# A change to a kernel

A Trainium2 kernel in Tile for eight cores. Each change is traced through the code before it is run; then its result is given, and at the end why.

## The inputs

From the reference program:

~~~python
kernel_name = 'mk_decoder_postln_d1_seqx_r4_730def'
~~~

The reference program's inputs, by name, type and shape, before any split over the cores:

~~~text
x: bfloat16 [4, 512, 256]
ctx_768: bfloat16 [4, 1601, 192]
L0_attn_Wq: bfloat16 [256, 256]
L0_attn_Wk: bfloat16 [256, 256]
L0_attn_Wv: bfloat16 [256, 256]
L0_attn_Wo: bfloat16 [256, 256]
L0_attn_gamma: bfloat16 [16]
L0_attn_beta: bfloat16 [16]
L0_xattn_Wq: bfloat16 [256, 512]
L0_xattn_Wk: bfloat16 [192, 512]
L0_xattn_Wv: bfloat16 [192, 512]
L0_xattn_Wo: bfloat16 [512, 256]
L0_xattn_bo: bfloat16 [256]
L0_ffn_gate_w: bfloat16 [8, 256]
L0_ffn_w1: bfloat16 [8, 512, 256]
L0_ffn_w2: bfloat16 [8, 256, 512]
L0_ffn_w3: bfloat16 [8, 512, 256]
~~~

## The kernel

This version passes the check below. Parts that the changes do not touch are left out, as marked.

~~~python
import concourse.bass as bass
import concourse.tile as tile
from concourse import mybir
from concourse.kernels.custom_comms.mesh import tile_mesh_allgather_device
BF = mybir.dt.bfloat16
F16 = mybir.dt.float16
F32 = mybir.dt.float32
AF = mybir.ActivationFunctionType
ALU = mybir.AluOpType
AX = mybir.AxisListType
L = 1601
NKT = 13
LAT = {"PE": {"PE": 0.0, "ACT": 0.26, "DVE": 0.22, "POOL": 0.2},
       "ACT": {"PE": 0.2, "ACT": 0.12, "DVE": 0.15, "POOL": 0.15},
       "DVE": {"PE": 0.12, "ACT": 0.15, "DVE": 0.13, "POOL": 0.16},
       "POOL": {"PE": 0.12, "ACT": 0.15, "DVE": 0.13, "POOL": 0.12}}
class Buf:
    def __init__(self, pool):
        self.pool, self.users, self.tile, self.idx = pool, [], None, None
    def __getitem__(self, k):
        return self.tile[k]
class Op:
    pass
class Sched:
    def __init__(self, pools):
        self.pools, self.ops = pools, []
        self.wr, self.rd = {}, {}
    def buf(self, pool):
        return Buf(pool)
    cur = 0.0
    def op(self, eng, fn, r=(), w=(), bufs=(), ready=0.0, bias=0.0):
        o = Op()
        o.w = list(w)
        o.eng, o.fn, o.ready, o.bias = eng, fn, ready, bias + self.cur
        o.deps, o.bufs, o.i = set(), list(bufs), len(self.ops)
        for n in r:
            o.deps.update(self.wr.get(n, ()))
        for n in w:
            o.deps.update(self.rd.get(n, ()))
            o.deps.update(self.wr.get(n, ()))
        for n in r:
            self.rd.setdefault(n, set()).add(o.i)
        for n in w:
            if n.startswith("+"):
                self.wr.setdefault(n, set()).add(o.i)
            else:
                self.wr[n], self.rd[n] = {o.i}, set()
        for b in bufs:
            b.users.append(o.i)
        o.deps.discard(o.i)
        self.ops.append(o)
        return o
    def run(self, slack=0.2):
# ... lines 54 to 59 left out
        for o in reversed(ops):
            rank[o.i] = min(d for _, d in o.eng) + max([rank[s] + 0.18 for s in succ[o.i]], default=0.0)
        free = {"ALL": 0.0, "PE": 0.0, "ACT": 0.0, "DVE": 0.0, "POOL": 0.0}
        end, on, done = {}, {}, set()
        queue = {}
# ... lines 65 to 67 left out
        while todo:
            cand = []
            for i in todo:
                o = ops[i]
                if not o.deps <= done:
                    continue
                t0, ok = o.ready, True
                for b in o.bufs:
                    if b.idx is None:
# ... lines 77 to 89 left out
                for e, d in o.eng:
                    if e == "ALL":
                        t = max([t0, free["PE"], free["ACT"], free["DVE"], free["POOL"]] + [end[x] + 0.25 for x in o.deps])
                    else:
                        t = max([t0, free[e]] + [end[x] + LAT[on[x]][e] for x in o.deps])
                    if best is None or t + d < best[0] + best[2]:
                        best = (t, e, d)
                cand.append((best[0], best[1], best[2], i))
            if not cand:
# ... lines 99 to 101 left out
                print({p: [(b.idx, [ops[u].w for u in b.users if u not in done]) for b in q[-3:]] for p, q in queue.items()})
            tm, e, _, _ = min(cand, key=lambda c: (c[0], -(rank[c[3]] + ops[c[3]].bias)))
            t, e, d, i = max((c for c in cand if c[1] == e and c[0] <= tm + slack),
                             key=lambda c: (rank[c[3]] + ops[c[3]].bias, -c[3]))
# ... lines 106 to 108 left out
            o.start, o.e = t, e
            end[i], on[i] = t + d, ("PE" if e == "ALL" else e)
            for f in (("PE", "ACT", "DVE", "POOL") if e == "ALL" else (e,)):
                free[f] = t + d
            for b in o.bufs:
                if b.idx is None:
                    p = phys.get(b.pool, b.pool)
                    b.idx = len(queue.setdefault(p, []))
                    queue[p].append(b)
            todo.discard(i)
            done.add(i)
            order.append(o)
        for o in order:
            for b in o.bufs:
                if b.tile is None:
                    b.tile = self.pools[b.pool][1]()
            o.fn(o.e)
        return max(end.values())
BIAS = (0, 0, 0, 10, 15, -5, 15, 15, 0, 5, 0)
SLACK = 0.02
DEN_LO = 1e-25
DEN_HI = 1e30
def input_shard_spec():
    return {
        "x": (("core_a", "core_b"), None, None),
        "ctx_768": (("core_a", "core_b"), None, None),
    }
def kernel(tc, ins, outs):
    nc = tc.nc
    out = outs[0]
    x = ins["x"][0]
    ctx = ins["ctx_768"][0]
    with (
        tc.sbuf_pool(name="const", bufs=1) as cp,
        tc.sbuf_pool(name="work", bufs=2) as wp,
        tc.psum_pool(name="pav", bufs=2) as pav,
        tc.psum_pool(name="psl", bufs=2) as psl,
        tc.psum_pool(name="pmm", bufs=2) as pmm,
    ):
        pools = {
            "S": (2, lambda: psl.tile([128, 2, 512], F32, name="s")),
            "M": (2, lambda: pmm.tile([128, 512], F32, name="m")),
            "H": (2, lambda: pmm.tile([128, 1024], F16, name="m")),
            "AV": (2, lambda: pav.tile([128, 512], F32, name="av")),
            "p2": (6, lambda: wp.tile([128, 2, 512], BF, name="p2", bufs=6)),
            "th": (3, lambda: wp.tile([128, 512], F32, name="th", bufs=3)),
            "u": (3, lambda: wp.tile([128, 512], F32, name="u", bufs=3)),
            "g": (3, lambda: wp.tile([128, 4, 128], BF, name="g", bufs=3)),
            "gh": (4, lambda: wp.tile([128, 4, 128], BF, name="gh", bufs=4)),
            "r": (3, lambda: wp.tile([128, 256], F32, name="r", bufs=3)),
# ... lines 159 to 161 left out
        ident = cp.tile([128, 128], F16, name="ident")
# ... lines 163 to 165 left out
        cen = cp.tile([128, 8, 16], F16, name="cen")
# ... lines 167 to 172 left out
        wqkv = cp.tile([128, 3, 2, 256], BF, name="wqkv")
        xT = cp.tile([128, 2, 512], BF, name="xT")
        gb = cp.tile([2, 4, 32], BF, name="gb")
# ... lines 176 to 178 left out
        nc.sync.dma_start(out=wqkv[:, 1], in_=wsrc[1])
        nc.sync.dma_start(out=xT[:], in_=x, transpose=True)
        ctxa = cp.tile([128, 1, 1616], BF, name="ctxa")
        ctxb = cp.tile([128, 1, 1616], BF, name="ctxb")
        nc.vector.memset(ctxa[:, :, 1600:1616], 0.0)
        nc.vector.memset(ctxb[:, :, 1600:1616], 0.0)
        nc.sync.dma_start(out=ctxa[:, :, 0:1600], in_=ctx[0:1600, 0:128], transpose=True)
        nc.sync.dma_start(out=ctxb[:, :, 0:1600], in_=ctx[0:1600, 64:192], transpose=True)
        nc.sync.dma_start(out=wqkv[:, 2], in_=wsrc[2])
        woT = cp.tile([128, 2, 256], BF, name="woT")
        nc.sync.dma_start(out=woT[:], in_=ins["L0_attn_Wo"][:], transpose=True)
        w1T = cp.tile([128, 8, 2, 512], BF, name="w1T")
        w3T = cp.tile([128, 8, 2, 512], BF, name="w3T")
        w2T = cp.tile([128, 8, 4, 256], BF, name="w2T")
        for e in range(8):
            nc.sync.dma_start(out=w1T[:, e], in_=ins["L0_ffn_w1"][e], transpose=True)
            nc.sync.dma_start(out=w3T[:, e], in_=ins["L0_ffn_w3"][e], transpose=True)
            nc.sync.dma_start(out=w2T[:, e], in_=ins["L0_ffn_w2"][e], transpose=True)
        wk2 = cp.tile([128, 2, 512], BF, name="wk2")
        wv2 = cp.tile([128, 2, 512], BF, name="wv2")
# ... lines 199 to 216 left out
        xo = cp.tile([128, 2, 256], BF, name="xo")
# ... lines 218 to 220 left out
        wq2 = cp.tile([128, 2, 512], BF, name="wq2")
        nc.gpsimd.dma_start(out=wq2[:], in_=ins["L0_xattn_Wq"].rearrange("(c p) n -> p c n", p=128))
        wo2 = cp.tile([128, 4, 256], BF, name="wo2")
        nc.gpsimd.dma_start(out=wo2[:], in_=ins["L0_xattn_Wo"].rearrange("(c p) n -> p c n", p=128))
        bo = cp.tile([128, 256], BF, name="bo")
        nc.gpsimd.dma_start(out=bo[:], in_=ins["L0_xattn_bo"][:].partition_broadcast(128))
        gwn = cp.tile([8, 256], BF, name="gwn")
        nc.gpsimd.dma_start(out=gwn[:], in_=ins["L0_ffn_gate_w"][:])
        masks = cp.tile([128, 2, 64], F16, name="masks")
# ... lines 230 to 233 left out
        mask = cp.tile([128, 64], F16, name="mask")
        nc.vector.tensor_copy(out=mask[:], in_=masks[:, bass.ds(h_dve, 1)].rearrange("p o f -> p (o f)"))
        eps5 = cp.tile([128, 1], F32, name="eps5")
        nc.vector.memset(eps5[:], 1e-5)
        mhalf = cp.tile([128, 1], F32, name="mhalf")
        nc.vector.memset(mhalf[:], -0.5)
        ones32 = cp.tile([128, 128], F32, name="ones32")
        nc.vector.memset(ones32[:], 1.0 / 256)
        knp = cp.tile([128, 4, 16, 32], F16, name="knp")
        qnp = cp.tile([128, 2, 16, 32], F16, name="qnp")
        nc.vector.memset(knp[:, :, :, 16:32], 0.0)
        nc.vector.memset(qnp[:, :, :, 16:32], 0.0)
        v1 = cp.tile([128, 4, 16, 17], F16, name="v1")
        nc.vector.memset(v1[:, :, :, 16:17], 1.0)
        v2 = cp.tile([128, NKT, 8, 65], BF, name="v2")
        nc.gpsimd.memset(v2[:, :, :, 64:65], 1.0)
        zer = cp.tile([128, 512], BF, name="zer")
        nc.vector.memset(zer[:], 0.0)
        pA = [cp.tile([128, 2, 2, 256], F16, name=f"pA{i}") for i in range(4)]
        for t in pA:
            nc.gpsimd.memset(t[:, :, :, 0:64], 0.0)
        def acc_mm(o, lhsT, rhs):
            nc.tensor.matmul(o, lhsT=lhsT, rhs=rhs, start=False, stop=True, skip_group_check=True)
        PE = lambda d: [("PE", d)]
        ACT = lambda d: [("ACT", d)]
        DVE = lambda d: [("DVE", d)]
        POOL = lambda d: [("POOL", d)]
        def copy(e, out, in_):
            if e == "ACT":
                nc.scalar.copy(out=out, in_=in_)
            elif e == "DVE":
                nc.vector.tensor_copy(out=out, in_=in_)
            else:
                nc.gpsimd.tensor_copy(out=out, in_=in_)
        def eng(e):
            return nc.vector if e == "DVE" else nc.gpsimd
        def evac(n, out, in_, r=(), w=(), bufs=(), bias=0.0):
            op([("ACT", n * 0.000833 + 0.06), ("DVE", n * 0.00104 + 0.06)], lambda e: copy(e, out(), in_()), r, w, bufs, bias=bias)
        def transposes(pt, src, n, r, w, b, off=0):
            def f(e):
                for c in range(n):
                    nc.tensor.transpose(pt[:, off + 128 * c:off + 128 * c + 128], src[:, 128 * c:128 * c + 128], ident[:])
            op(PE(0.066 * n), f, r, w, [b])
        wkT = cp.tile([128, 2, 256], F16, name="wkT")
        wvT = cp.tile([128, 2, 256], F16, name="wvT")
        wqT = cp.tile([128, 2, 256], F16, name="wqT")
        nc.scalar.preload_act_table_set("natural_log_exp_and_others")
        cenf = cen[:].rearrange("p a b -> p (a b)")
        def wprep(i, rhs, dst, nm, ready):
            b = Buf("M")
            def f(e):
                for dc in range(2):
                    for oc in range(2):
                        nc.tensor.matmul(b[:, 256 * dc + 128 * oc:256 * dc + 128 * oc + 128],
                                         lhsT=wqkv[:, i, oc, 128 * dc:128 * dc + 128],
                                         rhs=rhs, start=(oc + dc == 0), stop=True, skip_group_check=True)
            op(PE(0.27), f, [], ["p" + nm], [b], ready=ready)
            evac(512, lambda: dst[:], lambda: b[:].rearrange("p (a b) -> p a b", a=2), ["p" + nm], [nm], [b])
# ... lines 292 to 294 left out
        gbT = cp.tile([128, 2], F32, name="gbT")
        epc = cp.tile([128, 1], F32, name="epc")
        g0 = cp.tile([128, 2], F32, name="g0")
        g2 = cp.tile([128, 2], F32, name="g2")
        csq = cp.tile([128, 1], F32, name="csq")
        bg = Buf("M")
        op(PE(0.05), lambda e: nc.tensor.matmul(bg[:, 0:2], lhsT=gb[:].rearrange("p a b -> p (a b)"), rhs=ident[0:2, 0:2],
                                                start=True, stop=True), [], ["pg"], [bg], ready=6.5)
        op(DVE(0.07), lambda e: nc.vector.tensor_copy(out=g0[:], in_=bg[:, 0:2]), ["pg"], ["g0"], [bg])
        op(DVE(0.07), lambda e: nc.vector.tensor_tensor(out=g2[:], in0=g0[:], in1=g0[:], op=ALU.mult), ["g0"], ["g2"])
        op(DVE(0.07), lambda e: nc.vector.scalar_tensor_tensor(out=g2[:, 0:1], in0=g2[:, 0:1], scalar=16.0, in1=g2[:, 1:2],
                                                               op0=ALU.mult, op1=ALU.add), ["g2"], ["g2"])
        op(PE(0.3), lambda e: nc.tensor.matmul(bg[:, 4:5], lhsT=ones32[:], rhs=g2[:, 0:1], start=True, stop=True,
                                               skip_group_check=True), ["g2"], ["pg2"], [bg])
        op(DVE(0.07), lambda e: nc.vector.tensor_scalar(out=csq[:], in0=bg[:, 4:5], scalar1=1e-20, scalar2=None, op0=ALU.max),
           ["pg2"], ["csq"], [bg])
# ... lines 311 to 316 left out
        kT = cp.tile([128, 4, 512], F16, name="kT")
        qT = cp.tile([128, 4, 256], F16, name="qT")
        def feat(tag, b, ps3, dst, dstT):
            sq = Buf("th")
            ssq = cp.tile([128, 32], F32, name="ssq" + tag)
            rs = cp.tile([128, 32], F32, name="rs" + tag)
# ... lines 323 to 327 left out
            def lnexp(e):
                nc.scalar.activation(out=rs[:], in_=ssq[:], func=AF.Ln, scale=1.0 / 16, bias=eps5[:])
                nc.scalar.activation(out=rs[:], in_=rs[:], func=AF.Exp, scale=-0.5)
# ... lines 331 to 338 left out
            for i in range(2):
                def tr(e, i=i):
                    for g in range(4):
                        nc.tensor.transpose(ptv()[:, g, i], dst[:, i, 4 * g:4 * g + 4].rearrange("p a f -> p (a f)"), ident[:])
                op(PE(0.27), tr, [f"n{tag}{i}"], [f"t{tag}{i}"], [h])
            def ev(e):
                i_ = ptv().rearrange("p g n t -> p g (n t)")
                if e == "DVE":
                    nc.vector.tensor_scalar(out=dstT, in0=i_, scalar1=gbT[:, 0:1], scalar2=gbT[:, 1:2], op0=ALU.mult, op1=ALU.add)
                else:
                    nc.scalar.activation(out=dstT, in_=i_, func=AF.Identity, scale=gbT[:, 0:1], bias=gbT[:, 1:2])
            op([("DVE", 0.72), ("ACT", 1.1)], ev, [f"t{tag}0", f"t{tag}1", "gbT"], ["T" + tag], [h])
        def qproj():
            b = Buf("M")
            def f(e):
                for blk in range(2):
                    for dc in range(2):
                        nc.tensor.matmul(b[:, 256 * blk:256 * blk + 256],
                                         lhsT=xT[:, dc, bass.ds(h_pe + 256 * blk, 128, step=2)],
                                         rhs=wqT[:, dc], start=(dc == 0 and blk == 0), stop=(dc == 1), skip_group_check=True)
            op(PE(0.53), f, ["wqT"], ["projq"], [b], ready=5.5)
            feat("q", b, lambda: b[:].rearrange("p (b d) -> p b d", b=2), qnp[:], qT[:])
        def kproj1(tp):
            b = Buf("M")
            def f(e):
                for tt in range(2):
                    for dc in range(2):
                        t0 = (2 * tp + tt) * 128
                        nc.tensor.matmul(b[:, 256 * tt:256 * tt + 256], lhsT=xT[:, dc, t0:t0 + 128], rhs=wkT[:, dc],
                                         start=(dc == 0 and tt == 0), stop=(dc == 1), skip_group_check=True)
            op(PE(0.53), f, ["wkT"], [f"projk{tp}"], [b], ready=5.5)
            feat(f"k{tp}", b, lambda: b[:].rearrange("p (b d) -> p b d", b=2), knp[:, 2 * tp:2 * tp + 2],
                 kT[:, :, 256 * tp:256 * tp + 256])
        def vproj1(tp):
            b = Buf("M")
            def f(e):
                for tt in range(2):
                    for dc in range(2):
                        t0 = (2 * tp + tt) * 128
                        nc.tensor.matmul(b[:, 256 * tt:256 * tt + 256], lhsT=xT[:, dc, t0:t0 + 128], rhs=wvT[:, dc],
                                         start=(dc == 0 and tt == 0), stop=(dc == 1), skip_group_check=True)
            op(PE(0.53), f, ["wvT"], [f"pv{tp}"], [b], ready=5.5)
            evac(512, lambda: v1[:, 2 * tp:2 * tp + 2, :, 0:16], lambda: b[:].rearrange("p (n h f) -> p n h f", n=2, f=16),
                 [f"pv{tp}"], [f"v1{tp}"], [b])
        kT2 = cp.tile([128, 4, 1604], BF, name="kT2")
        def kvproj2():
            for kt in range(NKT):
                r = min(128, L - 128 * kt)
                b = Buf("AV")
                def f(e, b=b, kt=kt, r=r):
                    for i, c in enumerate((ctxa, ctxb)):
                        nc.tensor.matmul(b[0:r], lhsT=c[:, 0, 128 * kt:128 * kt + r], rhs=wv2[:, i],
                                         start=(i == 0), stop=(i == 1))
                op(PE(0.53), f, [], [f"pv2{kt}"], [b], ready=9.3)
                evac(512, lambda kt=kt, r=r: v2[0:r, kt, :, 0:64],
                     lambda b=b, r=r: b[0:r].rearrange("p (h f) -> p h f", f=64), [f"pv2{kt}"], [f"v2{kt}"], [b])
            for tq in range(4):
                for hp in range(4):
                    b = Buf("AV")
                    t0 = 401 * tq
                    def f(e, b=b, hp=hp, t0=t0):
                        for i, c in enumerate((ctxa, ctxb)):
                            nc.tensor.matmul(b[:, 0:401], lhsT=wk2[:, i, 128 * hp:128 * hp + 128],
                                             rhs=c[:, 0, t0:t0 + 401], start=(i == 0), stop=(i == 1))
                    op(PE(0.42), f, [], [f"pk2{tq}{hp}"], [b], ready=9.3)
                    evac(401, lambda hp=hp, t0=t0: kT2[:, hp, t0:t0 + 401], lambda b=b: b[:, 0:401],
                         [f"pk2{tq}{hp}"], [f"kT2{tq}{hp}"], [b])
        x1 = cp.tile([128, 2, 256], F32, name="x1")
        x1h = cp.tile([128, 2, 256], F16, name="x1h")
        x1b = cp.tile([128, 2, 256], F32, name="x1b")
        x2 = cp.tile([128, 2, 256], F32, name="x2")
        x2h = cp.tile([128, 2, 2, 256], F16, name="x2h")
        pows, sends = {}, []
        def layernorm(tag, rt, src, outs_):
            st = cp.tile([128, 6], F32, name="st" + tag)
            mv = cp.tile([128, 2], F32, name="mv" + tag)
            rs = cp.tile([128, 1], F32, name="lr" + tag)
# ... lines 416 to 419 left out
            def fpow(e):
                pows[tag] = p_ = nc.gpsimd.tensor_tensor(out=rs[:], in0=rs[:], in1=mhalf[:], op=ALU.pow)
                if tag == "x20":
                    tc.hold_ready_signals([list(range(8))], p_.ins)
# ... lines 424 to 427 left out
        def l1_block(blk):
            py = Buf("M")
            pyf = lambda: py[:, 0:272].rearrange("p (h f) -> p h f", f=17)
            first = [True]
            nu = 0
            avn = []
            for g in range(0, 4, 2 if blk == 0 else 1):
                for a in (0, 2):
                    sb = Buf("S")
                    gs = (g, g + 1) if blk == 0 else (g,)
                    w = 256 if blk == 0 else 512
                    p = pA[nu % 4]
                    pn = f"p1{nu % 4}"
                    tag = f"{blk}{nu}"
                    pf = p[:].rearrange("p e g c -> p e (g c)")
                    pv = pf.rearrange("p e (g c) -> p (e g) c", c=w)
                    def fs(e, sb=sb, gs=gs, w=w, a=a):
                        for gi, gg in enumerate(gs):
                            tiles = [(2 * blk + 1, 64, 64, 64), (2 * blk, 128, 0, 128)]
                            if blk == 1:
                                tiles += [(0, 256, 0, 128), (1, 384, 0, 128)]
                            for j, c0, q0, n in tiles:
                                for e2 in range(2):
                                    r0 = 32 * (a + e2)
                                    nc.tensor.matmul(sb[:, e2, w * gi + c0:w * gi + c0 + n],
                                                     lhsT=kT[r0:r0 + 16, gg, 128 * j:128 * j + 128],
                                                     rhs=qT[r0:r0 + 16, gg, 128 * blk + q0:128 * blk + q0 + n],
                                                     start=(gi == 0 and c0 == 64), stop=True, skip_group_check=True)
                    op(PE(0.5 if blk == 0 else 0.58), fs, ["Tq", "Tk0"] + ["Tk1"] * blk, ["sc" + tag], [sb])
                    def fq(e, sb=sb, pv=pv, w=w):
                        scv = sb[:].rearrange("p e (g c) -> p (e g) c", c=w)[:, :, 64:w]
                        if e == "ACT":
                            nc.scalar.activation(out=pv[:, :, 64:w], in_=scv, func=AF.Square)
                        else:
                            t = wp.tile([128, 1024], F16, name="t1", bufs=1)
                            tv = t[:].rearrange("p (m c) -> p m c", c=w)[:, :, 64:w]
                            nc.vector.tensor_copy(out=tv, in_=scv)
                            nc.vector.tensor_tensor(out=pv[:, :, 64:w], in0=tv, in1=tv, op=ALU.mult)
                    op([("ACT", 0.69 if blk == 0 else 0.8), ("DVE", 1.4 if blk == 0 else 1.65)], fq, ["sc" + tag], [pn], [sb])
                    def fm(e, pv=pv, w=w):
                        m = 1024 // w
                        pm = pv[:, :, 64:192].rearrange("p m (s c) -> p m s c", c=64)
                        mb = mask[:].unsqueeze(1).unsqueeze(1).to_broadcast([128, m, 2, 64])
                        eng(e).tensor_tensor(out=pm, in0=pm, in1=mb, op=ALU.mult)
                    op([("DVE", 0.335 if blk == 0 else 0.2), ("POOL", 1.1 if blk == 0 else 0.57)], fm, [pn], [pn])
                    def fa(e, gs=gs, pf=pf, w=w, a=a):
                        for gi, gg in enumerate(gs):
                            for e2 in range(2):
                                hd = 4 * gg + a + e2
                                for ji, j in enumerate((2 * blk + 1, 2 * blk, 0, 1)[0:2 if blk == 0 else 4]):
                                    nc.tensor.matmul(pyf()[:, hd], lhsT=pf[:, e2, w * gi + 128 * ji:w * gi + 128 * ji + 128],
                                                     rhs=v1[:, j, hd], start=first[0], stop=True, skip_group_check=True)
                                    first[0] = False
                    op(PE(0.3 if blk == 0 else 0.35), fa, [pn, "v10"] + ["v11"] * blk, ["av" + tag], [py])
                    avn.append("av" + tag)
                    nu += 1
            b = str(blk)
            dn = cp.tile([128, 16], F32, name="dn" + b)
            y = cp.tile([128, 256], F16, name="y" + b)
# ... lines 487 to 493 left out
            yT = cp.tile([128, 256], F16, name="yT" + b)
# ... lines 495 to 497 left out
            def fo(e):
                for c in range(2):
                    nc.tensor.matmul(po[:, 0:256], lhsT=yT[:, 128 * c:128 * c + 128], rhs=woT[:, c], start=(c == 0), stop=(c == 1))
            op(PE(0.264), fo, ["yT" + b], ["po" + b], [po])
            r = Buf("r")
# ... lines 503 to 508 left out
        qT2 = cp.tile([128, 2, 512], F16, name="qT2")
        den2 = cp.tile([128, 2, 2, 4], F32, name="den2")
        av = [Buf("AV"), Buf("AV")]
        def av_init():
            for i in range(2):
                op(PE(0.27), lambda e, i=i: nc.tensor.matmul(av[i][:], lhsT=zer[:, 0:128], rhs=zer[:], start=True, stop=True,
                                                             skip_group_check=True),
                   [f"v2{kt}" for kt in range(NKT)] + [f"kT2{t}{hp}" for t in range(4) for hp in range(4)], ["avx%d" % i], [av[i]])
        def l2_q(blk):
            b = str(blk)
            h = Buf("H")
            x1T = cp.tile([128, 256], F16, name="x1T" + b)
            transposes(h, x1h[:, blk], 2, ["x1h" + b], ["x1Tp" + b], h)
            evac(256, lambda: x1T[:], lambda: h[:, 0:256], ["x1Tp" + b], ["x1T" + b], [h])
            pq = Buf("M")
            def f(e):
                for hp in range(4):
                    for dc in range(2):
                        nc.tensor.matmul(pq[:, 128 * hp:128 * hp + 128], lhsT=wq2[:, dc, 128 * hp:128 * hp + 128],
                                         rhs=x1T[:, 128 * dc:128 * dc + 128], start=(hp == 0 and dc == 0), stop=True,
                                         skip_group_check=True)
            op(PE(0.53), f, ["x1T" + b], ["pq" + b], [pq])
            evac(512, lambda: qT2[:, blk], lambda: pq[:], ["pq" + b], ["qT2" + b], [pq])
        def l2_attn(blk, bias):
            for kt in range(NKT):
                r = min(128, L - 128 * kt)
                sb, p = Buf("S"), Buf("p2")
                tag = f"{blk}{kt}"
                kn = sorted({min(3, (128 * kt) // 401), min(3, (128 * kt + r - 1) // 401)})
                def fs(e, sb=sb, kt=kt, r=r):
                    for hp in range(4):
                        for e2 in range(2):
                            nc.tensor.matmul(sb[0:r, e2, 128 * hp:128 * hp + 128],
                                             lhsT=kT2[64 * e2:64 * e2 + 64, hp, 128 * kt:128 * kt + r],
                                             rhs=qT2[64 * e2:64 * e2 + 64, blk, 128 * hp:128 * hp + 128],
                                             start=(hp == 0), stop=True, skip_group_check=True)
                op(PE(0.45), fs, ([f"s2{blk}{kt - 1}"] if kt else []) + [f"qT2{blk}"] + [f"kT2{t}{hp}" for t in kn for hp in range(4)], ["s2" + tag], [sb], bias=bias)
                op(ACT(0.905), lambda e, sb=sb, p=p, r=r: nc.scalar.activation(out=p[0:r], in_=sb[0:r], func=AF.Exp, scale=0.125),
                   ["s2" + tag], ["p2" + tag, "+exps"], [sb, p], bias=bias)
                def fa(e, p=p, kt=kt, r=r):
                    for hp in range(4):
                        for e2 in range(2):
                            hd = 2 * hp + e2
                            acc_mm(av[hd // 4][:, 65 * (hd % 4):65 * (hd % 4) + 65], p[0:r, e2, 128 * hp:128 * hp + 128],
                                   v2[0:r, kt, hd])
                op(PE(0.35), fa, ["p2" + tag, f"v2{kt}", "avx0", "avx1"], [f"o2{tag}"], [p] + av, bias=bias)
        fbP = cp.tile([128, NKT * 128], BF, name="fbP")
        fbT = cp.tile([128, NKT * 128], BF, name="fbT")
        fbq = cp.tile([128, 2, 128], F16, name="fbq")
        identb = cp.tile([128, 128], BF, name="identb")
        nc.vector.tensor_copy(out=identb[:], in_=ident[:])
        def fallback(blk, y):
            mx = wp.tile([128, 4], F32, name="fmx", bufs=1)
            nm = wp.tile([128, 1], F32, name="fnm", bufs=1)
            rc = wp.tile([128, 1], F32, name="frc", bufs=1)
            nc.vector.memset(fbP[:, L:NKT * 128], 0.0)
            nc.vector.memset(fbq[:], 0.0)
            with tc.For_i(0, 4, hint_engines=()) as hp:
                for e2 in range(2):
                    rows = slice(64 * e2, 64 * e2 + 64)
                    nc.vector.tensor_copy(out=fbq[rows, e2], in_=qT2[rows, blk, bass.ds(128 * hp, 128)])
                    for ps in range(2):
                        for c in range(4):
                            n = min(401, L - 401 * c)
                            t = pmm.tile([128, 512], F32, name="m")
                            nc.tensor.matmul(t[:, 0:n], lhsT=fbq[:, e2],
                                             rhs=kT2[:, bass.ds(hp, 1), 401 * c:401 * c + n].rearrange("p o t -> p (o t)"),
                                             start=True, stop=True)
                            if ps == 0:
                                nc.vector.tensor_reduce(out=mx[:, c:c + 1], in_=t[:, 0:n], axis=AX.X, op=ALU.max)
                            else:
                                nc.scalar.activation(out=fbP[:, 401 * c:401 * c + n], in_=t[:, 0:n], func=AF.Exp,
                                                     scale=0.125, bias=nm[:])
                        if ps == 0:
                            nc.vector.tensor_reduce(out=nm[:], in_=mx[:], axis=AX.X, op=ALU.max)
                            nc.vector.tensor_scalar(out=nm[:], in0=nm[:], scalar1=-0.125, scalar2=None, op0=ALU.mult)
                    for k0 in range(0, NKT, 7):
                        k1 = min(NKT, k0 + 7)
                        t = pmm.tile([128, 1024], BF, name="m")
                        for kt in range(k0, k1):
                            nc.tensor.transpose(t[:, 128 * (kt - k0):128 * (kt - k0) + 128], fbP[:, 128 * kt:128 * kt + 128],
                                                identb[:])
                        nc.vector.tensor_copy(out=fbT[:, 128 * k0:128 * k1], in_=t[:, 0:128 * (k1 - k0)])
                    t = pmm.tile([128, 512], F32, name="m")
                    for kt in range(NKT):
                        r = min(128, L - 128 * kt)
                        nc.tensor.matmul(t[:, 0:65], lhsT=fbT[0:r, 128 * kt:128 * kt + 128],
                                         rhs=v2[0:r, kt, bass.ds(2 * hp + e2, 1)].rearrange("p o f -> p (o f)"),
                                         start=(kt == 0), stop=(kt == NKT - 1))
                    nc.vector.reciprocal(out=rc[:], in_=t[:, 64:65])
                    nc.vector.tensor_scalar(out=y[:, bass.ds(128 * hp + 64 * e2, 64)], in0=t[:, 0:64], scalar1=rc[:], scalar2=None,
                                            op0=ALU.mult)
        def guard(blk, y):
            b = str(blk)
            ok = cp.tile([128, 8], F32, name="ok" + b)
            cnt = cp.tile([128, 1], F32, name="cnt" + b)
            flag = cp.tile([1, 1], mybir.dt.int32, name="flag" + b)
            d = den2[:, blk].rearrange("p a h -> p (a h)")
            dn = [f"den{b}0", f"den{b}1"]
            op(DVE(0.07), lambda e: nc.vector.tensor_scalar(out=ok[:], in0=d, scalar1=DEN_LO, scalar2=None, op0=ALU.is_ge),
               dn, ["ok" + b])
            op(DVE(0.14), lambda e: nc.vector.scalar_tensor_tensor(out=ok[:], in0=d, scalar=DEN_HI, in1=ok[:], op0=ALU.is_le,
                                                                   op1=ALU.mult, accum_out=cnt[:]), dn + ["ok" + b], ["ok" + b])
            pf = Buf("M")
            op(PE(0.1), lambda e: nc.tensor.matmul(pf[0:1, 0:1], lhsT=cnt[:], rhs=ones32[:, 0:1], start=True, stop=True),
               ["ok" + b], ["pf" + b], [pf])
            op(DVE(0.07), lambda e: nc.vector.tensor_scalar(out=flag[:], in0=pf[0:1, 0:1], scalar1=3.999, scalar2=None,
                                                            op0=ALU.is_lt), ["pf" + b], ["flag" + b], [pf])
            def branch(e):
                rv = nc.values_load(flag[0:1, 0:1])
                with tc.If(rv != 0):
                    fallback(blk, y)
            op([("ALL", 0.7)], branch, ["flag" + b], [f"y2{b}0", f"y2{b}1"], [])
        def l2_out(blk):
            b = str(blk)
            pof = lambda i: av[i][:, 0:260].rearrange("p (h f) -> p h f", f=65)
            on = [f"o2{blk}{kt}" for kt in range(NKT)]
            for i in range(2):
                op(DVE(0.07), lambda e, i=i: nc.vector.tensor_copy(out=den2[:, blk, i], in_=pof(i)[:, :, 64]),
                   on, [f"den{blk}{i}"], av)
            dn = cp.tile([128, 2, 4], F32, name="dn2" + b)
            op(DVE(0.12), lambda e: nc.vector.reciprocal(out=dn[:], in_=den2[:, blk]), [f"den{blk}0", f"den{blk}1"], ["dn2" + b])
            y = cp.tile([128, 512], F16, name="y2" + b)
            for i in range(2):
                op(DVE(0.335), lambda e, i=i: nc.vector.tensor_tensor(
                    out=y[:, 256 * i:256 * i + 256].rearrange("p (h f) -> p h f", f=64), in0=pof(i)[:, :, 0:64],
                    in1=dn[:, i].unsqueeze(2).to_broadcast([128, 4, 64]), op=ALU.mult),
                   ["dn2" + b], [f"y2{b}{i}"], av)
                op(DVE(0.28), lambda e, i=i: nc.vector.memset(av[i][:, 0:260], 0.0), [f"y2{b}{i}"] + on, ["avx%d" % i], av,
                   bias=-3 if blk == 0 else -10)
            guard(blk, y)
            h = Buf("H")
            yT = cp.tile([128, 512], F16, name="y2T" + b)
            for i in range(2):
                transposes(h, y[:, 256 * i:256 * i + 256], 2, [f"y2{b}{i}"], [f"y2Tp{b}{i}"], h, off=256 * i)
            evac(512, lambda: yT[:], lambda: h[:, 0:512], [f"y2Tp{b}0", f"y2Tp{b}1"], ["y2T" + b], [h])
            po = Buf("M")
            def fo(e):
                for c in range(4):
                    nc.tensor.matmul(po[:, 0:256], lhsT=yT[:, 128 * c:128 * c + 128], rhs=wo2[:, c], start=(c == 0), stop=(c == 3))
            op(PE(0.53), fo, ["y2T" + b], ["po2" + b], [po])
            r = Buf("r")
            op(DVE(0.335), lambda e: nc.vector.tensor_tensor(out=r[:], in0=po[:, 0:256], in1=x1b[:, blk], op=ALU.add),
               ["po2" + b, "x1b" + b], ["r2" + b], [po, r])
            layernorm("x2" + b, r, "r2" + b, [(x2h[:, blk, 0], "x2h" + b, DVE(0.32)),
                                              (x2[:, blk], "x2" + b, [("DVE", 0.32), ("POOL", 0.7)])])
        x2T = cp.tile([128, 2, 2, 256], F16, name="x2T")
        gwT = cp.tile([128, 2, 8], F16, name="gwT")
        gbc = cp.tile([128, 2, 8, 128], F16, name="gbc")
        gw16 = cp.tile([8, 256], F16, name="gw16")
        def gate_setup():
            op(POOL(0.34), lambda e: nc.gpsimd.tensor_copy(out=gw16[:], in_=gwn[:]), [], ["gw16"], ready=14.0, bias=-40)
            h = Buf("H")
            def f(e):
                for c in range(2):
                    nc.tensor.transpose(h[:, 8 * c:8 * c + 8], gw16[:, 128 * c:128 * c + 128], ident[0:8, 0:8])
            op(PE(0.05), f, ["gw16"], ["gwTp"], [h], bias=-40)
            op(DVE(0.07), lambda e: nc.vector.tensor_copy(out=gwT[:], in_=h[:, 0:16].rearrange("p (c e) -> p c e", e=8)),
               ["gwTp"], ["gwT"], [h], bias=-40)
        def gate_block(blk):
            b = str(blk)
            op(DVE(0.335), lambda e: nc.vector.tensor_tensor(out=x2h[:, blk, 1], in0=x2[:, blk], in1=x2h[:, blk, 0],
                                                             op=ALU.subtract), ["x2" + b, "x2h" + b], ["x2l" + b])
            for i, nm in ((0, "x2h"), (1, "x2l")):
                h = Buf("H")
                transposes(h, x2h[:, blk, i], 2, [nm + b], [nm + "Tp" + b], h)
                evac(256, lambda i=i: x2T[:, blk, i], lambda h=h: h[:, 0:256], [nm + "Tp" + b], [nm + "T" + b], [h])
            ps = Buf("M")
            def f(e):
                for n in range(4):
                    i, c = n // 2, n % 2
                    nc.tensor.matmul(ps[:, 0:8], lhsT=x2T[:, blk, i, 128 * c:128 * c + 128], rhs=gwT[:, c],
                                     start=(n == 0), stop=(n == 3))
            op(PE(0.12), f, ["x2hT" + b, "x2lT" + b, "gwT"], ["gsp" + b], [ps])
            s = cp.tile([128, 8], F32, name="gs" + b)
            m8 = cp.tile([128, 8], F32, name="m8" + b)
            ex = cp.tile([128, 8], F32, name="gex" + b)
            nm = cp.tile([128, 1], F32, name="gnm" + b)
            sm = cp.tile([128, 1], F32, name="gsm" + b)
            gt = cp.tile([128, 8], F16, name="gt" + b)
            op(DVE(0.07), lambda e: nc.vector.tensor_copy(out=s[:], in_=ps[:, 0:8]), ["gsp" + b], ["gs" + b], [ps])
            op(DVE(0.08), lambda e: nc.vector.max(out=m8[:], in_=s[:]), ["gs" + b], ["m8" + b])
            op(DVE(0.07), lambda e: nc.vector.tensor_scalar(out=nm[:], in0=m8[:, 0:1], scalar1=-1.0, scalar2=None, op0=ALU.mult),
               ["m8" + b], ["nm" + b])
            op(ACT(0.19), lambda e: nc.scalar.activation(out=ex[:], in_=s[:], func=AF.Exp, bias=nm[:]),
               ["gs" + b, "nm" + b], ["gex" + b, "+exps"])
            op(DVE(0.14), lambda e: nc.vector.scalar_tensor_tensor(out=ex[:], in0=s[:], scalar=m8[:, 1:2], in1=ex[:], op0=ALU.is_ge,
                                                                   op1=ALU.mult, accum_out=sm[:]),
               ["gs" + b, "m8" + b, "gex" + b], ["gex" + b])
            op(DVE(0.08), lambda e: nc.vector.reciprocal(out=sm[:], in_=sm[:]), ["gex" + b], ["gsm" + b])
            op(DVE(0.13), lambda e: nc.vector.tensor_scalar(out=gt[:], in0=ex[:], scalar1=sm[:], scalar2=1.0 if blk else 0.5,
                                                            op0=ALU.mult, op1=ALU.mult), ["gsm" + b, "gex" + b], ["gt" + b])
            h = Buf("H")
            def fb(e):
                for e2 in range(8):
                    nc.tensor.transpose(h[:, 128 * e2:128 * e2 + 128], gt[:, e2:e2 + 1].to_broadcast([128, 128]), ident[:])
            op(PE(0.53), fb, ["gt" + b], ["gbp" + b], [h])
            evac(1024, lambda: gbc[:, blk].rearrange("p e t -> p (e t)"), lambda: h[:], ["gbp" + b], ["gbc" + b], [h])
        def moe(blk, bias):
            c0 = 260 if blk == 0 else 0
            b_ = str(blk)
            dn_ = []
            for e_ in range(8):
                tag = f"{blk}{e_}"
                wrdy = 12.5 + 3.6 * e_
                gseq = [f"g{blk}{e_ - 1}"] if e_ else (["g07"] if blk else [])
                if e_ == 3:
                    gseq = gseq + ["gbc" + b_]
                seq = [f"h3{blk}{e_ - 1}"] if e_ else (["h307"] if blk else [])
                if (blk == 0 and e_ < 2) or (blk == 1 and e_ % 3 == 2):
                    B1, B3 = Buf("M"), Buf("M")
                    bb = [B1, B3]
                    p1, p3 = (lambda B1=B1: B1[:]), (lambda B3=B3: B3[:])
                    b1, b3 = [B1], [B3]
                else:
                    B1 = Buf("S")
                    p1, p3 = (lambda B1=B1: B1[:, 0]), (lambda B1=B1: B1[:, 1])
                    b1, b3 = [B1], [B1]
                def up(e, w, p, e_=e_):
                    for ft in range(4):
                        for dc in range(2):
                            nc.tensor.matmul(p()[:, 128 * ft:128 * ft + 128], lhsT=w[:, e_, dc, 128 * ft:128 * ft + 128],
                                             rhs=x2T[:, blk, 0, 128 * dc:128 * dc + 128], start=(ft == 0 and dc == 0), stop=True,
                                             skip_group_check=True)
                op(PE(0.53), lambda e, p=p1, up=up: up(e, w1T, p), ["x2hT" + b_] + seq + (["gbc" + b_] if e_ >= 2 else []), ["h1" + tag], b1, ready=wrdy, bias=bias)
                op(PE(0.53), lambda e, p=p3, up=up: up(e, w3T, p), ["x2hT" + b_, "h1" + tag], ["h3" + tag], b3, ready=wrdy, bias=bias)
                g, gh = Buf("g"), Buf("gh")
                if blk == 0:
# ... lines 737 to 739 left out
                    op(DVE(0.6), lambda e, t=t, u=u, p=p1: nc.vector.scalar_tensor_tensor(
                        out=u[:], in0=t[:], scalar=1.0, in1=p(), op0=ALU.add, op1=ALU.mult),
                       ["h1" + tag, "th" + tag], ["u" + tag], b1 + [t, u], bias=bias)
                else:
                    u = Buf("u")
                    op(ACT(0.48), lambda e, u=u, p=p1: nc.scalar.activation(out=u[:], in_=p(), func=AF.Silu),
                       ["h1" + tag, "tbl2"], ["u" + tag], b1 + [u], bias=bias)
                op(DVE(0.6), lambda e, g=g, u=u, p=p3: nc.vector.tensor_tensor(
                    out=g[:].rearrange("p f t -> p (f t)"), in0=u[:], in1=p(), op=ALU.mult),
                   ["h3" + tag, "u" + tag] + gseq, ["g" + tag], b3 + [u, g], bias=bias)
                op([("DVE", 0.335), ("POOL", 1.1)], lambda e, g=g, gh=gh, e_=e_: eng(e).tensor_tensor(
                    out=gh[:], in0=g[:], in1=gbc[:, blk, e_].unsqueeze(1).to_broadcast([128, 4, 128]), op=ALU.mult),
                   ["g" + tag, "gbc" + b_], ["gh" + tag], [g, gh], bias=bias)
                def down(e, gh=gh, e_=e_):
                    for ft in range(4):
                        for i in range(2):
                            acc_mm(av[i][:, c0:c0 + 128], gh[:, ft], w2T[:, e_, ft, 128 * i:128 * i + 128])
                op(PE(0.53), down, ["gh" + tag] + (["avx0", "avx1"] if blk else []), ["mo" + tag], [gh] + av, ready=wrdy, bias=bias)
                dn_.append("mo" + tag)
            r = Buf("r")
# ... lines 760 to 764 left out
            mine = cp.tile([128, 256], BF, name="mine" + b_)
            every = cp.tile([128, 8, 256], BF, name="every" + b_)
            layernorm("x3" + b_, r, "r3" + b_, [(mine[:], "mine" + b_, DVE(0.32))])
            def send(e):
                tile_mesh_allgather_device(tc, every[:], mine[:], "R p f -> S p R f", replica_groups=[list(range(8))])
                dst = out[:, 256 * blk:256 * blk + 256].rearrange("b (p two) d -> p b (two d)", two=2)
                src = every[:].rearrange("p (b two) d -> p b (two d)", two=2)
                nc.sync.dma_start(out=dst[:, 0:2], in_=src[:, 0:2])
                nc.scalar.dma_start(out=dst[:, 2:4], in_=src[:, 2:4])
            if blk == 0:
                op(POOL(4.0), send, ["mine" + b_], ["send" + b_])
            else:
                sends.append(send)
        def group(bias, *fs):
            sch.cur = bias
            for f in fs:
                f()
            sch.cur = 0.0
        bs = BIAS
        group(bs[0], qproj, lambda: kproj1(0), lambda: vproj1(0))
        group(bs[10], lambda: kproj1(1), lambda: vproj1(1))
        op(ACT(1.28), lambda e: nc.scalar.preload_act_table_set("exp_and_others"), ["+lnexp"], ["tbl"], bias=30)
        group(bs[1], lambda: l1_block(0), lambda: l2_q(0))
        group(bs[2], lambda: l1_block(1), lambda: l2_q(1))
        group(bs[3], kvproj2, av_init, gate_setup)
        group(bs[4], lambda: l2_attn(0, 0))
        group(bs[5], lambda: l2_out(0), lambda: gate_block(0))
        group(bs[6], lambda: l2_attn(1, 0))
        group(bs[7], lambda: l2_out(1), lambda: gate_block(1))
        op(ACT(1.28), lambda e: nc.scalar.preload_act_table_set("silu_and_others"), ["+exps"], ["tbl2"])
        group(bs[8], lambda: moe(0, 0))
        group(bs[9], lambda: moe(1, 0))
        E_ = mybir.EngineType
        with tc.manual_schedule(engines={E_.PE, E_.Activation, E_.DVE, E_.Pool}):
            print("model", sch.run(SLACK))
        sends[0]("POOL")
~~~

## The check

Each version is built for the chip and then run in the instruction-level simulator with its race detector on. The run must end, and the outputs must be finite and agree with the reference within bounds. A version can fail by a data race, a semaphore race, a deadlock, NaN or inf, wrong values, a read of memory that it has not written, or a refusal by the build. The simulator fills memory that was never written with NaN and refuses most reads of bytes that still belong to an earlier tile. Tile gives a tile its slot at its first write; tiles of one tag take their slots in the order in which the code first writes them, while other ready work may be reordered; a deadlock over slots is found when the kernel is built. The race detector takes semaphore waits and drains, with what follows from them, as order. Queue order serves between TensorE's matmuls and transposes, except in the row-tile case below; on another engine it does not order a compute instruction's write after an earlier compute instruction's read, whatever the distance. It also counts as data races, when nothing orders them, two engines on one PSUM bank and 32-partition quadrant, reads included; two matmuls from different row tiles of one tiling mode into one bank and quadrant; and two Pool instructions in which different Q7 cores both read or both write the same 16 partitions, the cores being counted from each operand's start partition. A wait on an engine's compute instruction covers its earlier compute instructions. Most reads of SBUF or PSUM bytes last written under another tensor's name are refused, padding included.

## Change 1, to the kernel above

~~~diff
--- before.py
+++ after.py
@@ -124,8 +124,8 @@
                     b.tile = self.pools[b.pool][1]()
             o.fn(o.e)
         return max(end.values())
-BIAS = (0, 0, 0, 10, 15, -5, 15, 15, 0, 5, 0)
-SLACK = 0.02
+BIAS = (0, 5, 5, 20, 20, -5, 10, 10, -5, 10, 0, 30, 10, 30, 60, -30, 10)
+SLACK = 0.1
 DEN_LO = 1e-25
 DEN_HI = 1e30
 def input_shard_spec():
@@ -381,7 +381,7 @@
             evac(512, lambda: v1[:, 2 * tp:2 * tp + 2, :, 0:16], lambda: b[:].rearrange("p (n h f) -> p n h f", n=2, f=16),
                  [f"pv{tp}"], [f"v1{tp}"], [b])
         kT2 = cp.tile([128, 4, 1604], BF, name="kT2")
-        def kvproj2():
+        def vproj2():
             for kt in range(NKT):
                 r = min(128, L - 128 * kt)
                 b = Buf("AV")
@@ -392,6 +392,7 @@
                 op(PE(0.53), f, [], [f"pv2{kt}"], [b], ready=9.3)
                 evac(512, lambda kt=kt, r=r: v2[0:r, kt, :, 0:64],
                      lambda b=b, r=r: b[0:r].rearrange("p (h f) -> p h f", f=64), [f"pv2{kt}"], [f"v2{kt}"], [b])
+        def kproj2():
             for tq in range(4):
                 for hp in range(4):
                     b = Buf("AV")
@@ -557,7 +558,7 @@
         fbq = cp.tile([128, 2, 128], F16, name="fbq")
         identb = cp.tile([128, 128], BF, name="identb")
         nc.vector.tensor_copy(out=identb[:], in_=ident[:])
-        def fallback(blk, y):
+        def fallback(blk, y, t):
             mx = wp.tile([128, 4], F32, name="fmx", bufs=1)
             nm = wp.tile([128, 1], F32, name="fnm", bufs=1)
             rc = wp.tile([128, 1], F32, name="frc", bufs=1)
@@ -570,7 +571,6 @@
                     for ps in range(2):
                         for c in range(4):
                             n = min(401, L - 401 * c)
-                            t = pmm.tile([128, 512], F32, name="m")
                             nc.tensor.matmul(t[:, 0:n], lhsT=fbq[:, e2],
                                              rhs=kT2[:, bass.ds(hp, 1), 401 * c:401 * c + n].rearrange("p o t -> p (o t)"),
                                              start=True, stop=True)
@@ -582,14 +582,12 @@
                         if ps == 0:
                             nc.vector.tensor_reduce(out=nm[:], in_=mx[:], axis=AX.X, op=ALU.max)
                             nc.vector.tensor_scalar(out=nm[:], in0=nm[:], scalar1=-0.125, scalar2=None, op0=ALU.mult)
-                    for k0 in range(0, NKT, 7):
-                        k1 = min(NKT, k0 + 7)
-                        t = pmm.tile([128, 1024], BF, name="m")
+                    for k0 in range(0, NKT, 4):
+                        k1 = min(NKT, k0 + 4)
                         for kt in range(k0, k1):
-                            nc.tensor.transpose(t[:, 128 * (kt - k0):128 * (kt - k0) + 128], fbP[:, 128 * kt:128 * kt + 128],
-                                                identb[:])
+                            nc.tensor.matmul(t[:, 128 * (kt - k0):128 * (kt - k0) + 128], lhsT=fbP[:, 128 * kt:128 * kt + 128],
+                                             rhs=identb[:], start=(kt == k0), stop=True, skip_group_check=True)
                         nc.vector.tensor_copy(out=fbT[:, 128 * k0:128 * k1], in_=t[:, 0:128 * (k1 - k0)])
-                    t = pmm.tile([128, 512], F32, name="m")
                     for kt in range(NKT):
                         r = min(128, L - 128 * kt)
                         nc.tensor.matmul(t[:, 0:65], lhsT=fbT[0:r, 128 * kt:128 * kt + 128],
@@ -617,8 +615,8 @@
             def branch(e):
                 rv = nc.values_load(flag[0:1, 0:1])
                 with tc.If(rv != 0):
-                    fallback(blk, y)
-            op([("ALL", 0.7)], branch, ["flag" + b], [f"y2{b}0", f"y2{b}1"], [])
+                    fallback(blk, y, pf)
+            op([("ALL", 0.7)], branch, ["flag" + b], [f"y2{b}0", f"y2{b}1"], [pf])
         def l2_out(blk):
             b = str(blk)
             pof = lambda i: av[i][:, 0:260].rearrange("p (h f) -> p h f", f=65)
@@ -704,12 +702,12 @@
                     nc.tensor.transpose(h[:, 128 * e2:128 * e2 + 128], gt[:, e2:e2 + 1].to_broadcast([128, 128]), ident[:])
             op(PE(0.53), fb, ["gt" + b], ["gbp" + b], [h])
             evac(1024, lambda: gbc[:, blk].rearrange("p e t -> p (e t)"), lambda: h[:], ["gbp" + b], ["gbc" + b], [h])
-        def moe(blk, bias):
+        def moe(blk, biases):
             c0 = 260 if blk == 0 else 0
             b_ = str(blk)
             dn_ = []
             for e_ in range(8):
-                tag = f"{blk}{e_}"
+                tag, bias = f"{blk}{e_}", biases[e_]
                 wrdy = 12.5 + 3.6 * e_
                 gseq = [f"g{blk}{e_ - 1}"] if e_ else (["g07"] if blk else [])
                 if e_ == 3:
@@ -785,15 +783,19 @@
         group(bs[10], lambda: kproj1(1), lambda: vproj1(1))
         op(ACT(1.28), lambda e: nc.scalar.preload_act_table_set("exp_and_others"), ["+lnexp"], ["tbl"], bias=30)
         group(bs[1], lambda: l1_block(0), lambda: l2_q(0))
-        group(bs[2], lambda: l1_block(1), lambda: l2_q(1))
-        group(bs[3], kvproj2, av_init, gate_setup)
+        group(bs[2], lambda: l1_block(1))
+        group(bs[11], lambda: l2_q(1))
+        group(bs[3], vproj2)
+        group(bs[12], kproj2, av_init, gate_setup)
         group(bs[4], lambda: l2_attn(0, 0))
-        group(bs[5], lambda: l2_out(0), lambda: gate_block(0))
+        group(bs[5], lambda: l2_out(0))
+        group(bs[13], lambda: gate_block(0))
         group(bs[6], lambda: l2_attn(1, 0))
-        group(bs[7], lambda: l2_out(1), lambda: gate_block(1))
+        group(bs[7], lambda: l2_out(1))
+        group(bs[14], lambda: gate_block(1))
         op(ACT(1.28), lambda e: nc.scalar.preload_act_table_set("silu_and_others"), ["+exps"], ["tbl2"])
-        group(bs[8], lambda: moe(0, 0))
-        group(bs[9], lambda: moe(1, 0))
+        moe(0, [bs[8] if e < 4 else bs[15] for e in range(8)])
+        moe(1, [bs[9] if e < 4 else bs[16] for e in range(8)])
         E_ = mybir.EngineType
         with tc.manual_schedule(engines={E_.PE, E_.Activation, E_.DVE, E_.Pool}):
             print("model", sch.run(SLACK))
~~~

### Trace

1. Hunks, in order.
 (a) `BIAS` grows from 11 to 17 entries and `SLACK` goes from 0.02 to 0.1. Only the order and the engines chosen by `Sched.run` are touched.
 (b) `kvproj2` is split into `vproj2` and `kproj2`, with the bodies kept.
 (c) `fallback(blk, y, t)` takes a PSUM buffer. Its three `pmm.tile(... name="m")` calls go, and the bf16 transposes in groups of 7 become matmuls against `identb` in groups of 4.
 (d) `branch` passes `pf` and lists `[pf]` in its bufs.
 (e) `moe(blk, biases)` takes one bias per expert.
 (f) The calls are regrouped: `l2_q(1)`, `kproj2`, `gate_block(0)` and `gate_block(1)` get their own biases, and `moe` is called outside `group`.

2. (a) Do the indices fit? The entries are 0, 5, 5, 20, 20, -5, 10, 10, -5, 10, 0, 30, 10, 30, 60, -30, 10, which is 17 values. The highest index used is `bs[16]`, so every index exists.

3. (b, f) Does the registration order change? Dependencies come from names at `op` time. Before: l1(0), q(0), l1(1), q(1), v then k projections, `av_init`, `gate_setup`, attn(0), out(0), gate(0), attn(1), out(1), gate(1), `tbl2`, moe(0), moe(1). After: the same sequence. `o.deps` is therefore unchanged, and only priorities move. `av_init` still reads all 13 `v2` names and all 16 `kT2` names, so the long-lived `av` buffers are taken after every projection buffer of tag `av` has been used.

4. (e) Is `bias` still bound where `moe` uses it? `tag, bias = f"{blk}{e_}", biases[e_]` binds it in each trip. For e_=0 of block 0 it is -5, for e_=3 it is -5, and for e_=7 it is -30; for block 1 all are 10. The lists have 8 entries. After the loop it stays a bound local, so a use in the left-out lines there would still resolve.

5. (c) Is `t[...]` legal on a `Buf`? `__getitem__` returns `self.tile[k]`, and `run` sets the tile before the first user's `fn`, which is the matmul `pf[0:1, 0:1]`. Branch depends on `flag`, which depends on `pf`, so the tile exists at emission. "M" is `[128, 512]` F32, 2048 bytes, one bank. PSUM stays at 2 + 4 + 2 = 8 banks.

6. Walk of `fallback`. Scores: for c=0 to 2, n=401; for c=3, n=min(401, 1601-1203)=398. Each matmul has `start=True` on `t[:, 0:n]` and is read over the same 0:n, by DVE when ps=0 and by ACT when ps=1. The columns read are always columns just written. `fbP` gets 0:1601 from Exp and 1601:1664 from the memset, so every column is written under its own name.

7. New matmuls: `lhsT=fbP[:, 128*kt:...]`, `rhs=identb[:]` gives fbP_block.T @ I, the transpose. Both operands are bf16 in SBUF and the output is F32 in PSUM, as TensorE requires. k0 = 0, 4, 8 gives four blocks in columns 0:512, exactly one bank; k0=12 gives one block in 0:128. Does `start=(kt == k0)` leave blocks 2 to 4 adding to old scores? The Trainium skill's PSUM page says the first matmul with the flag clears the bits of the whole 2 KiB bank on the quadrants it writes, and later ones overwrite where bits are clear. M=128 covers all four quadrants and the columns are disjoint, so kt=1 at 128:256 overwrites.

8. Evacuation `fbT[:, 128*k0:128*k1]` from `t[:, 0:128*(k1-k0)]`: 512, 512, 512 and 128 columns, total 1664 = 13*128. bf16 values pass through F32 exactly. The final product accumulates 13 matmuls in `t[:, 0:65]` with `start=(kt == 0)`; the last has r=65 rows of `fbT` and `v2`, both written.

9. One buffer now replaces a rotating pair. Can PE overwrite `t` while DVE or ACT reads? Every reuse is a tracked access to the same tile, so Tile adds the wait and the chain is serial. Across the `For_i` back edge the default is a full barrier. The DVE read of `t` for `flag` precedes the branch through `values_load(flag)` and the same tile tracking.

10. (d) Slots. Listing `pf` in branch's bufs makes the model hold its slot until the branch is emitted. Does anything between `flag` and `branch` need that slot? Branch takes no further buffer and its only new dependency is `flag`, so it can always run. Real Tile emission follows that order, and the fallback no longer requests any `m` slot inside the `If`; the requests it dropped were not counted by the model. `h` of `l2_out` starts after `y2`, which the branch writes.

11. Can the new biases corner the slots? `u` (3) is the first question: block 1 could take all three while `u07` waits, since `g10` needs `g07`. Block 1 e0 takes "S" only after `h307`, and two "S" slots make e1 wait for e7's release, that is `g07`. Only `u10` can precede it, so this closes.

12. `p2` (6): block 1's Exps could fill all six while `o20` still needs slots, since `o21` waits for `avx` from `l2_out(0)`. The biases are now 20 against 10 (15 and 15 before), which favours block 0, as does its longer rank. The slot rule in `run` is left out, so this cannot be settled by line; the change moves it in the safe direction. It stays a residual risk.

13. "M" pairs: B1 of e0 or e1 of block 0 holds one slot and B3 needs another. The other holders are `py`, `pq`, `ps`, `pf` and `po`, each of which releases without a second slot. `py`'s first user already needs `v10`/`v11` and the scores. No cycle appears among the printed holders; `feat`'s users are partly left out.

14. Does a reordering lose a value? The memset of `av[i][:, 0:260]` reads `y2{b}{i}` and the `o2` names and writes `avx`; `o21` and block 1's `down` read `avx`. Block 0's `down` uses columns 260:388, which the memset does not cover. Those columns had bits set by `av_init` with `start=True` and zeros. No dependency relies on bias.

15. Tables: `tbl2` reads `+exps`, whose writers include `gex0` and `gex1`, and these follow both branches through `y2`. A fallback Exp therefore never follows the silu load. The Tanh lines of block 0 are left out, so their tie to `tbl` is not judged.

16. Forecast: dependencies are identical, the fallback stays correct on one bank, and the slot accounting becomes more faithful. The riskiest new access is the PE writing `pf` inside the branch after `flag` read it, closed by `op([("ALL", 0.7)], branch, ["flag" + b], ..., [pf])` and the tile's tracking. The remaining risk is a slot deadlock from the new priorities. A pass is expected.

Verdict before the run: it passes the check (chance of passing: 83 in 100).

### Result

The version passed the check.

## Why change 1 passed

A near version deadlocked:

~~~text
concourse.bass_interp.DeadlockException: Deadlock detected!
Tile m_1080 (needed by I-1066, BassTileConditionalBlock from kernel.py::620) is waiting for a slot of tag 'm' (without tag= or offset=, a tile's tag is its name) of pool 'pmm' (bufs=2); only 1 of that tag's slots is held (by m_938), but this control-flow block can't start until as many are free as its body uses.
If the tiles on a line above must be live at the same time, raise bufs= for their tag or give some of them another tag.
Core 0, ins I-1199, InstTensorScalarPtr from kernel.py::488 deadlocked waiting for instruction I-1066, BassTileConditionalBlock from kernel.py::620 to start in instruction I-1199
[cut]
~~~

From that version to this one:

~~~diff
--- before.py
+++ after.py
@@ -559,5 +559,5 @@
         identb = cp.tile([128, 128], BF, name="identb")
         nc.vector.tensor_copy(out=identb[:], in_=ident[:])
-        def fallback(blk, y):
+        def fallback(blk, y, t):
             mx = wp.tile([128, 4], F32, name="fmx", bufs=1)
             nm = wp.tile([128, 1], F32, name="fnm", bufs=1)
@@ -572,5 +572,4 @@
                         for c in range(4):
                             n = min(401, L - 401 * c)
-                            t = pmm.tile([128, 512], F32, name="m")
                             nc.tensor.matmul(t[:, 0:n], lhsT=fbq[:, e2],
                                              rhs=kT2[:, bass.ds(hp, 1), 401 * c:401 * c + n].rearrange("p o t -> p (o t)"),
@@ -584,12 +583,10 @@
                             nc.vector.tensor_reduce(out=nm[:], in_=mx[:], axis=AX.X, op=ALU.max)
                             nc.vector.tensor_scalar(out=nm[:], in0=nm[:], scalar1=-0.125, scalar2=None, op0=ALU.mult)
-                    for k0 in range(0, NKT, 7):
-                        k1 = min(NKT, k0 + 7)
-                        t = pmm.tile([128, 1024], BF, name="m")
+                    for k0 in range(0, NKT, 4):
+                        k1 = min(NKT, k0 + 4)
                         for kt in range(k0, k1):
-                            nc.tensor.transpose(t[:, 128 * (kt - k0):128 * (kt - k0) + 128], fbP[:, 128 * kt:128 * kt + 128],
-                                                identb[:])
+                            nc.tensor.matmul(t[:, 128 * (kt - k0):128 * (kt - k0) + 128], lhsT=fbP[:, 128 * kt:128 * kt + 128],
+                                             rhs=identb[:], start=(kt == k0), stop=True, skip_group_check=True)
                         nc.vector.tensor_copy(out=fbT[:, 128 * k0:128 * k1], in_=t[:, 0:128 * (k1 - k0)])
-                    t = pmm.tile([128, 512], F32, name="m")
                     for kt in range(NKT):
                         r = min(128, L - 128 * kt)
@@ -619,6 +616,6 @@
                 rv = nc.values_load(flag[0:1, 0:1])
                 with tc.If(rv != 0):
-                    fallback(blk, y)
-            op([("ALL", 0.7)], branch, ["flag" + b], [f"y2{b}0", f"y2{b}1"], [])
+                    fallback(blk, y, pf)
+            op([("ALL", 0.7)], branch, ["flag" + b], [f"y2{b}0", f"y2{b}1"], [pf])
         def l2_out(blk):
             b = str(blk)
~~~

The place most likely to break is the conditional block in `guard`. The message states the rule: "this control-flow block can't start until as many are free as its body uses". In the near version the body of `tc.If(rv != 0)` first-writes its own `m` tiles from `t = pmm.tile([128, 512], F32, name="m")` and `t = pmm.tile([128, 1024], BF, name="m")`, while `branch` lists `[]` as its bufs. So `Sched.run` counts no M slot for it. The build stopped with one of the two slots held by m_938, so the block could not start; I-1199, InstTensorScalarPtr, waited for that block, I-1066. The holder's release probably sat behind the block in the order fixed by `manual_schedule`; the message does not name that link.

In this version the body requests no `m` tile. `fallback(blk, y, pf)` works in the bank that `pf` already holds, and `op([("ALL", 0.7)], branch, ..., [pf])` makes the model keep that slot until the branch is emitted. The block therefore has no `m` slots to wait for, whatever the new biases place in the other one. The reuse stays correct because the four transposing matmuls fill 4*128 = 512 fp32 columns, one bank, and `start=(kt == k0)` clears its written-bits first. Whether the simulated run enters the fallback is not shown.

On a chip. No chip run of this version is shown, and a pass in the simulator leaves that open.

The trace in hindsight. The forecast was right. Step 10 decided it: "the fallback no longer requests any `m` slot inside the `If`; the requests it dropped were not counted by the model". It did not state that a block waits for all its body's slots before starting.

Step 12 is false in "block 1's Exps could fill all six while `o20` still needs slots". Every attention Exp writes `+exps`, and `o.deps.update(self.wr.get(n, ()))` adds the earlier writers of a written name, "+" names included, so every block 0 Exp precedes every block 1 Exp. The printed lines settle that question, and the biases have no part in it.

Step 10 errs in "its only new dependency is `flag`": the old `branch` read `flag` too, and as a writer of the `y2` names it also waits for their earlier writers and for the two memsets that read them. None of these needs a further M slot, so the step's conclusion holds. Step 13's list of other holders is short: among others, the "H" buffers share the tag `m`, and block 1's e_=2 and e_=5 also take an M pair. The pass settles the slot doubt of step 13 for this schedule; that step leaned on left-out lines.

To carry over. When emission order is fixed by hand, check how many slots of each tag a conditional body first-writes, and whether the model that orders the code counts them; a body working in a tile already held asks for none.
